# A change to a kernel

A Trainium2 kernel in raw Bass. Each change is traced through the code before it is run; then its result is given, and at the end why.

## The inputs

From the reference program:

~~~python
kernel_name = 'mk_prb_d1_jaxref_r8_12c2d6'
~~~

The reference program's inputs, by name, type and shape:

~~~text
L0_attn_hidden_states: float32 [4, 512, 512]
L0_attn_Wq: float32 [4096, 512]
L0_attn_Wk: float32 [1024, 512]
L0_attn_Wv: float32 [1024, 512]
L0_attn_Wo: float32 [512, 4096]
L0_attn_Wg: float32 [4096, 512]
L0_attn_Win: float32 [32, 512]
L0_attn_dt_bias: float32 [32]
L0_attn_A_log_bias: float32 [32]
L0_attn_gnorm_w: float32 [128]
L0_ffn_router_w: float32 [512, 16]
L0_ffn_router_b: float32 [16]
L0_ffn_router_bias: float32 [16]
L0_ffn_ew1: float32 [16, 512, 128]
L0_ffn_eb1: float32 [16, 128]
L0_ffn_ew2: float32 [16, 512, 128]
L0_ffn_eb2: float32 [16, 128]
L0_ffn_ew3: float32 [16, 128, 512]
L0_ffn_eb3: float32 [16, 512]
L0_ffn_sw1: float32 [512, 256]
L0_ffn_sb1: float32 [256]
L0_ffn_sw2: float32 [512, 256]
L0_ffn_sb2: float32 [256]
L0_ffn_sw3: float32 [256, 512]
L0_ffn_sb3: float32 [512]
~~~

## The kernel

This version passes the check below. Parts that the changes do not touch are left out, as marked.

~~~python
from contextlib import ExitStack
import numpy as np
import concourse.bass as bass
from concourse import mybir
F32 = mybir.dt.float32
F32R = mybir.dt.float32r
I32 = mybir.dt.int32
ALU = mybir.AluOpType
ACT = mybir.ActivationFunctionType
AX = mybir.AxisListType
P = 128
HID = 512
KC = HID // P
H, KV, D = 32, 8, 128
HG = H // KV
B, L = 4, 512
NCH = L // P
HALVES = 2
ROWS = B // HALVES
NT = ROWS * NCH
NTA = HALVES * NT
TOK = NT * P
E, GROUPS = 16, 4
EG = E // GROUPS
PICKS = 2
MT = NTA * PICKS + E
# ... lines 27 to 37 left out
RT = E + E * E + MT
def build(nc, x, order, wq, wg, wkv, wo, wlog, dtb, alog, gnw, rb, rbias, ws1, wm, brow, b1, b2, rtab, cos, sin,
          gdram, xnd, xts, coefd, rld, bdram, slotmap, part, osd, out):
    ctx = ExitStack()
    with ctx:
        place = {}
        def sb(name, shape, dt=F32):
            t = ctx.enter_context(nc.sbuf_tensor(name, shape, dt))
            place[name] = (nc.sbuf_base - 4 * int(np.prod(shape[1:])), shape)
            return t
        def as_f32(name):
            offset, shape = place[name]
# ... lines 50 to 57 stand in the diff
        dt = coef[:, 1]
        wdec = coef[:, 2]
        cdec = coef[:, 3]
        hcoef = sb("hcoef", [P, ROWS, 4, NCH, HG])
        slots = sb("slots", [P, NTA * PICKS], I32)
        gates = sb("gates", [P, NTA * PICKS])
        tokid = sb("tokid", [P, NTA], I32)
        sidx = sb("sidx", [P, 2 * PICKS], I32)
# ... lines 66 to 73 stand in the diff
        wol = sb("wol", [P, HG, 512], F32R)
        wkvh = sb("wkvh", [P, KC, 256], F32R)
        wkvl = sb("wkvl", [P, KC, 256], F32R)
        stage = sb("stage", [P, 2, 512])
        qh = sb("qh", [P, HG, 512], F32R)
        ql = sb("ql", [P, HG, 512], F32R)
        kh = sb("kh", [P, 512], F32R)
        kl = sb("kl", [P, 512], F32R)
        knh = sb("knh", [P, 3, P], F32R)
        knl = sb("knl", [P, 3, P], F32R)
        vh = sb("vh", [P, 512], F32R)
        vl = sb("vl", [P, 512], F32R)
        vf = sb("vf", [P, 512])
# ... lines 87 to 94 stand in the diff
        gbc = sb("gbc", [P, 2, 512])
        gm = sb("gm", [P, 2, 512])
        wfh = sb("wfh", [P, 512], F32R)
# ... lines 98 to 100 left out
        stl = sb("stl", [P, 512], F32R)
# ... lines 102 to 109 left out
        onesr = sb("onesr", [P, P], F32R)
# ... lines 111 to 120 left out
        rmseps = sb("rmseps", [P, 1])
        one = sb("one", [P, 1])
        def flat(t):
# ... lines 124 to 130 stand in the diff
        wlh = wgfh[:, 0:KC * LW].rearrange("p (k n) -> p k n", k=KC)
        wll = wgfl[:, 0:KC * LW].rearrange("p (k n) -> p k n", k=KC)
        wlraw = rflat[:, 0:KC * LW].rearrange("p (k n) -> p k n", k=KC)
        brraw = gmflat[0:E + 1, 0:768]
        brh, brl = wgfh[0:E + 1, 1024:1792], wgfl[0:E + 1, 1024:1792]
        bst = zhf[:, 0:6 * NTA].rearrange("p (t n) -> p t n", t=NTA)
        mv = zhf[:, 128:128 + 2 * NTA].rearrange("p (t n) -> p t n", t=NTA)
# ... lines 138 to 149 left out
        def xt_parts(t):
            if t < NT:
                ts = slice(t * P, (t + 1) * P)
# ... lines 153 to 157 left out
        m12 = gflat[:, 768:1280].rearrange("p (k t n) -> p k t n", k=PICKS, t=NTA)
# ... lines 159 to 163 left out
        limits, below, tileno = rtb[:, 0:E], rtb[:, E:E + E * E], rtb[:, E + E * E:RT]
        qflat, lflat = flat(qhf), flat(qlf)
        def ranks(i):
            return qflat[:, i * 256:(i + 1) * 256].rearrange("p (t n) -> p t n", t=NTA)
        before_t = [ranks(0), ranks(1)]
# ... lines 169 to 185 stand in the diff
        w3h = [woh[:, j, :] for j in range(2)]
        w3l = [wol[:, j, :] for j in range(2)]
# ... lines 188 to 193 left out
        mgs = [gmflat[:, 256 + j * P:256 + (j + 1) * P] for j in range(2)]
        mht = [gmflat[:, 512 + j * P:512 + (j + 1) * P] for j in range(2)]
# ... lines 196 to 212 stand in the diff
        per_step = dict(
            proj=10, tr=2, score=4, cstate=3, yinter=3, yintra=4, ssq=4, oproj=4,
            vraw=1, ropehi=5, vhi=1, knhi=1, dec=4, expg=3, vwhi=3, whi=4, sthi=3, tanh=4, ysq=4, ssqc=4,
            rsln=1, rms=1, zhi=4,
            coef=1, roperd=5, rope=5, q3lo=1, knlo=1, wsc=4, wlo=4, vwlo=3, stt=3, stlo=3, yt=3, y=4, gated=4, u=4, z=4, accd=4,
            ropelo=4, vlo=1, gmask=4, zlo=4,
# ... lines 219 to 245 left out
        xn_out = [sem(f"xn_out{j}") for j in range(4)]
# ... lines 247 to 261 left out
        b3_in = sem("b3_in")
# ... lines 263 to 273 left out
        slots_made = sem("slots_made")
# ... lines 275 to 277 left out
        u_up = sem("u_up")
        u_act = sem("u_act")
        u_silu = sem("u_silu")
        u_mul = sem("u_mul")
        u_hi = sem("u_hi")
        u_lo = sem("u_lo")
        u_down = sem("u_down")
        u_add = sem("u_add")
        m12_in = [sem("m12_in0"), sem("m12_in1")]
        m3_in = [sem("m3_in0"), sem("m3_in1")]
        mb_in = [sem(f"mb_in{j}") for j in range(4)]
        mx_in = [sem(f"mx_in{j}") for j in range(4)]
        m12_hi = sem("m12_hi")
        m12_lo = sem("m12_lo")
# ... lines 292 to 295 left out
        mx_lo = sem("mx_lo")
# ... lines 297 to 299 left out
        m_h = sem("m_h")
        m_ht = sem("m_ht")
        mh_hi = sem("mh_hi")
# ... lines 303 to 312 stand in the diff
        def value(name, s, half, k):
            n = per_step[name]
# ... lines 315 to 317 left out
        class At:
            def __init__(self, eng, s, half):
                self.eng, self.s, self.half = eng, s, half
            def wait(self, name, k):
                self.put(S[name], value(name, self.s, self.half, k))
            def before(self, name, k):
                self.put(S[name], value(name, self.s, self.half, k - per_step[name]))
            def put(self, semaphore, count):
                if self.eng is nc.sync:
                    hold(self.eng, semaphore, count)
# ... lines 328 to 331 left out
        def hold(eng, semaphore, count):
            eng.wait_ge(semaphore, count)
            eng.sem_inc(passed, 1)
# ... lines 335 to 339 left out
        def u_count(half, f):
            return half * 4 + f + 1
        def shared_base(half):
            return piece_base(half) + 6 + 14 * KV
        def z_lo(pool, at, c, hi=zh, lo=zl):
            at.wait("zhi", c + 1)
            nc.gpsimd.tensor_tensor(lo[:], yb[:, c, :], hi[:].bitcast(F32), ALU.subtract).then_inc(S["zlo"], 1)
        block = ctx.enter_context(nc.Block())
        @block.sync
        def _(sp):
# ... lines 350 to 352 left out
            sp.sem_inc(m12_lo, 2)
# ... lines 354 to 359 left out
            for j in range(XQ):
                if j < 4:
                    sp.dma_start(acc[:, 2 * j:2 * j + 2, :], xv[:, 2 * j:2 * j + 2, :]).then_inc(x_in[j], 16)
                else:
                    sp.dma_start((gate, yb)[j - 4][:], xv[:, 4 * j - 8:4 * j - 4, :]).then_inc(x_in[j], 16)
# ... lines 365 to 371 left out
            for t in range(NTA + 1):
                if t > NT:
                    hold(sp, xt_lo, t)
                    for k in range(2):
                        hi_lo = (qh, ql)[k]
                        sp.dma_start(xts[k, :, t - 1 - NT, :], plain(hi_lo[:, (t - 1) % 4, :])).then_inc(
                            xts_out[(t - 1) % 4], 16)
                if t < NTA:
                    hold(sp, xt_made, t + 1)
                    sp.dma_start(xnd[t], xring[t % 4]).then_inc(xn_out[t % 4], 16)
# ... lines 382 to 395 left out
            def attention(half):
                with sp.Fori(0, KV) as kv:
                    kvn = (kv + 1) % KV
                    for b in range(ROWS):
                        s = half * STEPS + kv * ROWS + b
                        at = At(sp, s, half)
                        def gload(c):
# ... lines 403 to 412 left out
                            sp.dma_start(gbc[:, c % 2, :].rearrange("p (h i) -> p h i", h=HG), src).then_inc(
# ... lines 414 to 416 left out
                        def row(w, k, j):
# ... lines 418 to 447 left out
            def shared_bias(half):
                hold(sp, br_out, 48)
                At(sp, half * STEPS + STEPS, half).wait("oproj", 4)
                sp.dma_start(plain(b3s), bdram[E, :, 256:768]).then_inc(b3_in, 16)
# ... lines 452 to 459 left out
            sp.dma_start(rtb, rtab.partition_broadcast(P)).then_inc(rt_in, 16)
            for blk in range(2):
# ... lines 462 to 464 left out
                for k in range(2):
                    src = xts[k, :, blk * NCH:(blk + 1) * NCH, :].rearrange("p t (k n) -> p k t n", k=KC)
                    for kc in range(KC):
                        dst = plain((xnh, xnl)[k][:, kc, blk * L:(blk + 1) * L])
                        sp.dma_start(dst.rearrange("p (t n) -> p t n", t=NCH), src[:, kc]).then_inc(xn_in[blk], 16)
# ... lines 470 to 473 left out
            hold(sp, u_add, 8)
            sp.dma_start(part.rearrange("t p n -> p t n"), acc[:]).then_inc(part_out, 16)
            hold(sp, part_out, 16)
            sp.dma_start(acc[:], xv[:, NT:NTA, :]).then_inc(x1_in, 16)
            attention(1)
            shared_pieces(1)
# ... lines 480 to 519 stand in the diff
            made = [0]
            def link(ins):
                made[0] += 1
                ins.then_inc(const_made, 1)
                pool.wait_ge(const_made, made[0])
# ... lines 525 to 539 left out
            def split_lo(half, n, hi_out, lo_out):
                pool.wait_ge(wsplit_hi, piece_base(half) + n[0] + 1)
                g.tensor_tensor(lo_out, stage[:, n[1], 0:lo_out.shape[-1]], hi_out.bitcast(F32), ALU.subtract).then_inc(wsplit_lo, 1)
            for t in range(NTA):
                if t % NT == 0:
                    pool.wait_ge(ln_rstd, t // NT + 1)
                if t >= 4:
                    pool.wait_ge(xn_out[t % 4], 16 * (t // 4))
                    pool.wait_ge(xt_tr, t - 3)
                g.tensor_scalar(xring[t % 4], xtile(t), mv[:, t, 0:1], rstd[:, t:t + 1], ALU.subtract,
                                ALU.mult).then_inc(xt_made, 1)
# ... lines 551 to 558 left out
            for j in range(4):
                pool.wait_ge(xn_out[j], 16 * 4)
# ... lines 561 to 564 left out
            def attention(half):
                with pool.Fori(0, KV) as kv:
                    for b in range(ROWS):
# ... lines 568 to 571 left out
                        def gmasked(c):
# ... lines 573 to 577 left out
                            g.tensor_tensor(gm[:, c % 2, :].rearrange("p (h i) -> p h i", h=HG),
                                            gbc[:, c % 2, :].rearrange("p (h i) -> p h i", h=HG),
                                            amask[:].unsqueeze(1).broadcast_to([P, HG, P]),
                                            ALU.add).then_inc(S["gmask"], 1)
                        def rope_lo(i, hi, lo):
                            at.wait("ropehi", i + 1)
                            g.tensor_tensor(lo, t2[:, (5 * b + i) % 2, :], hi.bitcast(F32),
                                            ALU.subtract).then_inc(S["ropelo"], 1)
# ... lines 586 to 595 left out
                        g.tensor_tensor(vl[:], vf[:], vh[:].bitcast(F32), ALU.subtract).then_inc(S["vlo"], 1)
# ... lines 597 to 606 left out
                        for c in range(NCH - 1):
# ... lines 608 to 618 left out
                            elif half == 1 and c == 0:
                                g.tensor_copy(sidx[:], slots[:, bass.ds(kv * 4, 4)]).then_inc(sc_copied, 1)
                                g.tensor_copy(stok[:], tokid[:, bass.ds(kv * 2, 2)]).then_inc(sc_copied, 1)
# ... lines 622 to 626 left out
            def flush(half):
# ... lines 628 to 634 left out
                at.wait("zlo", 4)
            def h_lo(half, f):
                pool.wait_ge(u_hi, u_count(half, f))
                g.tensor_tensor(HL[f], gm[:, f % 2, :], HH[f].bitcast(F32), ALU.subtract).then_inc(u_lo, 1)
# ... lines 639 to 641 left out
            g.memset(yb[:], 0.0).then_inc(cleared, 1)
# ... lines 643 to 648 left out
            pool.wait_ge(slots_made, 1)
            attention(1)
            flush(1)
            def gather_x(k):
                if k >= 4:
                    pool.wait_ge(mx_tr, k - 3)
                g.indirect_dma_start(xraw[k % 4], None, xnd.rearrange("t p n -> (t p) n"),
                                     bass.IndirectOffsetOnAxis(ap=idxt[:, k:k + 1], axis=0)).then_inc(mx_in[k % 4], 16)
            pool.wait_ge(idx_in, 16)
            pool.wait_ge(u_up, u_count(1, 0))
# ... lines 659 to 666 stand in the diff
                if t >= 4:
                    pool.wait_ge(cb, t - 3)
                for k in range(PICKS):
                    r = (PICKS * t + k) % 8
                    g.indirect_dma_start(picked[r], None, osd.rearrange("p i n -> (p i) n"),
# ... lines 672 to 686 stand in the diff
            a = nc.scalar
            def split_hi(half, n, hi_out):
                act.wait_ge(stg[n[1]], ((piece_base(half) + n[0] - n[1]) // 2 + 1) * 16)
                a.activation(hi_out, stage[:, n[1], 0:hi_out.shape[-1]], ACT.Copy).then_inc(wsplit_hi, 1)
# ... lines 691 to 698 left out
            a.activation(gn[:], gn[:], ACT.Copy, scale=0.5).then_inc(aseq, 1)
            a.activation(b1t[:], b1t[:], ACT.Copy, scale=0.5).then_inc(aseq, 1)
# ... lines 701 to 703 left out
            a.activation(wlh, wlraw, ACT.Copy).then_inc(wl_hi, 1)
            for r in range(HALVES):
                act.wait_ge(ln_stats, r + 1)
                ts = slice(r * NT, (r + 1) * NT)
                a.activation(rstd[:, ts], mv[:, ts, 1], ACT.Sqrt, bias=lneps[:, 0:1]).then_inc(ln_std, 1)
                for t in range(r * NT, (r + 1) * NT):
# ... lines 710 to 712 left out
                    a.activation(xt_parts(t)[0], PJ[t % 2][:].rearrange("p (k n) -> p k n", k=KC),
                                 ACT.Copy).then_inc(xt_hi, 1)
# ... lines 715 to 717 left out
            a.activation(brh, brraw, ACT.Copy).then_inc(br_hi, 1)
# ... lines 719 to 730 left out
            def rms_batch(at, half):
                at.before("ssqc", 4)
                a.activation(rs[:], rs[:], ACT.Ln, scale=1.0 / D, bias=rmseps[:, 0:1]).then_inc(S["rsln"], 1)
                at.wait("rsln", 1)
                a.activation(rs[:], rs[:], ACT.Exp, scale=-0.5).then_inc(S["rms"], 1)
            def z_hi(at, c, hi=zh):
# ... lines 737 to 741 left out
                a.activation(hi[:], yb[:, c, :], ACT.Copy).then_inc(S["zhi"], 1)
            def attention(half):
                with act.Fori(0, KV) as kv:
                    for b in range(ROWS):
# ... lines 746 to 751 left out
                        def rope_hi(i, hi):
                            at.wait("rope", i + 1)
                            a.activation(hi, t2[:, (5 * b + i) % 2, :], ACT.Copy).then_inc(S["ropehi"], 1)
# ... lines 755 to 808 left out
                        for c in range(NCH):
# ... lines 810 to 812 left out
                            a.activation(wfh[:], gm[:, c % 2, :], ACT.Copy).then_inc(S["whi"], 1)
                            if c < 3:
# ... lines 815 to 822 left out
                                a.activation(sth[:], st[:], ACT.Copy).then_inc(S["sthi"], 1)
# ... lines 824 to 828 left out
                            if c:
                                at.wait("ssq", c)
                                a.activation(rs[:, c - 1, :], TR[:], ACT.Copy).then_inc(S["ssqc"], 1)
                            at.wait("y", c + 1)
                            a.activation(y2[:], yb[:, c, :], ACT.Square).then_inc(S["ysq"], 1)
                        at.wait("ssq", 4)
                        a.activation(rs[:, 3, :], TR[:], ACT.Copy).then_inc(S["ssqc"], 1)
# ... lines 836 to 845 left out
            def h_act(half, f):
                act.wait_ge(u_up, u_count(half, f))
                if f >= 2:
                    act.wait_ge(u_mul, u_count(half, f - 2))
                    act.wait_ge(u_lo, u_count(half, f - 2))
                bias = b1t[:, f % 2:f % 2 + 1]
                a.activation(t2[:, f % 2, :], UP[f % 2][0][:], ACT.Identity, scale=0.5, bias=bias)
                a.activation(gm[:, f % 2, :], UP[f % 2][0][:], ACT.Tanh, scale=0.5, bias=bias).then_inc(u_act, 1)
            def h_hi(half, f):
                act.wait_ge(u_mul, u_count(half, f))
                a.activation(HH[f], gm[:, f % 2, :], ACT.Copy).then_inc(u_hi, 1)
# ... lines 857 to 864 left out
            for f in (2, 3):
                h_act(0, f)
                h_hi(0, f)
            act.wait_ge(u_down, NT)
            for j in range(4):
                split_hi(1, (2 + j, j % 2), wqh[:, j, :])
# ... lines 871 to 883 stand in the diff
            def x_hi(k):
                act.wait_ge(mx_tr, k + 1)
                a.activation(mxh[k % 2], MX[k % 2][:].rearrange("p (k n) -> p k n", k=KC), ACT.Copy).then_inc(mx_hi, 1)
            def evict(i):
                act.wait_ge(m_dn, i + 1 + 4)
                if i >= 4:
                    act.wait_ge(mo_out[i % 4], mo_from + 16 * (i // 4))
                a.activation(mo[i % 4], MO[i % 2][:], ACT.Copy).then_inc(m_ev, 1)
# ... lines 892 to 905 stand in the diff
                a.activation(mth[i % 2], MU[i % 2][:, 0:P], ACT.Tanh, scale=0.5).then_inc(m_tanh, 1)
                if i + 2 < MT:
                    x_hi(i + 2)
                act.wait_ge(m_ht, i + 1)
                a.activation(mhh[i % 4], MH[:, 0:P], ACT.Copy, scale=0.5).then_inc(mh_hi, 1)
                if i + 2 < MT:
# ... lines 912 to 914 left out
                if i + 1 < MT:
                    w3_hi(i + 1)
                if i:
# ... lines 918 to 926 stand in the diff
                nc.tensor.matmul(out_, a_hi, b_hi, start=first, stop=False)
                nc.tensor.matmul(out_, a_hi, b_lo, start=False, stop=False)
                return nc.tensor.matmul(out_, a_lo, b_hi, start=False, stop=last)
# ... lines 930 to 960 left out
            def out_proj(at, c, heads=range(HG), hi=zh, lo=zl, bank=OU):
                if heads[0] == 0:
                    at.wait("zlo", c + 1)
# ... lines 964 to 972 left out
            def attention(half):
                with pe.Fori(0, KV) as kv:
                    for b in range(ROWS):
                        s = half * STEPS + kv * ROWS + b
                        at = At(pe, s, half)
                        rows = slice(b * L, (b + 1) * L)
                        if half == 1:
                            pe.wait_ge(xn_in[b], 16 * 2 * KC)
                        def weights(n):
                            pe.wait_ge(wsplit_lo, piece_base(half) + kv * 14 + 6 + n + 2)
# ... lines 983 to 1061 left out
                        if half == 1:
                            pe.wait_ge(u_add, NT)
# ... lines 1064 to 1103 left out
            def shared_up(half, f):
                blk, j = f // 2, f % 2
                rows = slice(blk * L, (blk + 1) * L)
                for i, bank in enumerate(UP[f % 2]):
                    for k in range(KC):
                        ws = slice(i * 512 + k * P, i * 512 + (k + 1) * P)
                        ins = mm3(bank[:], FW[j][0][:, ws], FW[j][1][:, ws], xnh[:, k, rows], xnl[:, k, rows], k == 0,
                                  k == KC - 1)
                ins.then_inc(u_up, 1)
            def first_ups(half):
                at = At(pe, half * STEPS + STEPS, half)
                pe.wait_ge(wsplit_lo, shared_base(half) + 2)
                at.before("gated", 4)
                shared_up(half, 0)
                pe.wait_ge(wsplit_lo, shared_base(half) + 4 + 2)
# ... lines 1119 to 1134 stand in the diff
            for f in (2, 3):
                pe.wait_ge(u_mul, u_count(0, f - 2))
                shared_up(0, f)
            at = At(pe, STEPS, 0)
            at.wait("accd", 4)
            pe.wait_ge(b3_in, 16)
            shared_down(0, 0)
            pe.wait_ge(u_mul, u_count(0, 2))
# ... lines 1143 to 1145 left out
            nc.tensor.matmul(PJ[1][:, 0:NTA * E], ones[:], mflat, start=True, stop=True).then_inc(rk_done, 1)
# ... lines 1147 to 1151 left out
            def turn_x(k):
                pe.wait_ge(mx_in[k % 4], 16 * (k // 4 + 1))
                if k >= 2:
                    pe.wait_ge(mx_lo, k - 1)
# ... lines 1156 to 1159 left out
            def expert_up(i):
                pe.wait_ge(mx_lo, i + 1)
                pe.wait_ge(m12_lo, i + 1 + 2)
                pe.wait_ge(mb_in[i % 4], 32 * (i // 4 + 1))
                if i >= 2:
                    pe.wait_ge(m_h, i - 1)
# ... lines 1166 to 1170 left out
                nc.tensor.matmul(bank, onesr[0:2, :], mb12[i % 4], start=False, stop=True).then_inc(m_up, 1)
            def turn_h(i):
                pe.wait_ge(m_h, i + 1)
                if i:
                    pe.wait_ge(mh_lo, i)
                nc.tensor.transpose(MH[:, 0:P], mht[i % 2], ident[:]).then_inc(m_ht, 1)
            def expert_down(i):
                pe.wait_ge(mh_lo, i + 1)
                pe.wait_ge(m3_lo, i + 1 + 2)
                if i >= 2:
                    pe.wait_ge(m_ev, i - 1)
# ... lines 1182 to 1210 stand in the diff
            n = [0]
            dve.wait_ge(const_made, CONSTS)
            dve.wait_ge(const_in, 16 * CONST_DMAS)
            def link(ins):
                n[0] += 1
                ins.then_inc(dseq, 1)
                dve.wait_ge(dseq, n[0])
# ... lines 1218 to 1222 left out
            def aggregate(r):
# ... lines 1224 to 1227 left out
                ts = slice(r * NT, (r + 1) * NT)
                v.reciprocal(rstd[:, ts], rstd[:, ts]).then_inc(ln_rstd, 1)
            def low_parts(t):
# ... lines 1231 to 1234 left out
                v.tensor_tensor(lo, PJ[t % 2][:].rearrange("p (k n) -> p k n", k=KC), plain(hi),
                                ALU.subtract).then_inc(xt_lo, 1)
# ... lines 1237 to 1241 left out
            v.tensor_tensor(wll, wlraw, plain(wlh), ALU.subtract).then_inc(wl_lo, 1)
# ... lines 1243 to 1251 left out
            v.tensor_tensor(brl, brraw, plain(brh), ALU.subtract).then_inc(br_lo, 1)
# ... lines 1253 to 1267 left out
            v.tensor_scalar(dd, uu, 1.0, None, ALU.subtract).then_inc(to_act, 1)
# ... lines 1269 to 1278 left out
            v.tensor_tensor(gg, gg, bc(nA[:], [P, NTA, H], 1), ALU.mult).then_inc(g_made, 1)
# ... lines 1280 to 1302 left out
            def attention(half):
                with dve.Fori(0, KV) as kv:
                    for b in range(ROWS):
# ... lines 1306 to 1364 left out
                        v.tensor_tensor(ql[:, 3, :], t2[:, (5 * b + 4) % 2, :], qh[:, 3, :].bitcast(F32),
                                        ALU.subtract).then_inc(S["q3lo"], 1)
                        at.wait("knhi", 1)
                        v.tensor_tensor(knl[:], TR[:, 0:3 * P].rearrange("p (a b) -> p a b", a=3),
                                        knh[:].bitcast(F32), ALU.subtract).then_inc(S["knlo"], 1)
# ... lines 1370 to 1372 left out
                        for c in range(NCH):
# ... lines 1374 to 1376 left out
                            v.tensor_tensor(wfl[:], gm[:, c % 2, :], wfh[:].bitcast(F32),
                                            ALU.subtract).then_inc(S["wlo"], 1)
# ... lines 1379 to 1396 left out
                            if c:
                                at.wait("yinter", c)
                                at.wait("expg", c)
                                v.tensor_tensor(yb[:, c, :], YE[:], yb[:, c, :], ALU.mult).then_inc(S["yt"], 1)
                            if c < 3:
                                at.wait("sthi", c + 1)
                                v.tensor_tensor(stl[:], st[:], sth[:].bitcast(F32), ALU.subtract).then_inc(
                                    S["stlo"], 1)
                            at.wait("yintra", c + 1)
                            if c:
                                at.wait("yt", c)
                                v.tensor_tensor(yb[:, c, :], YI[:], yb[:, c, :], ALU.add).then_inc(S["y"], 1)
                            else:
                                at.wait("zlo", 1)
                                v.tensor_copy(yb[:, 0, :], YI[:]).then_inc(S["y"], 1)
# ... lines 1412 to 1414 left out
                        for c in range(NCH):
# ... lines 1416 to 1421 left out
                            v.tensor_tensor(yv, yv, gate[:, :, c * P:(c + 1) * P], ALU.mult).then_inc(S["u"], 1)
# ... lines 1423 to 1426 left out
            def flush_acc(half):
                at = At(dve, half * STEPS + STEPS, half)
                for c in range(NCH):
                    late_acc(at, c, 1, TOU[c])
            def h_mul(half, f):
                gv = gm[:, f % 2, :]
                dve.wait_ge(u_act, u_count(half, f))
                v.scalar_tensor_tensor(gv, gv, 1.0, t2[:, f % 2, :], ALU.add, ALU.mult).then_inc(u_silu, 1)
# ... lines 1435 to 1445 stand in the diff
                for i, pick in enumerate((first, second)):
                    link(v.tensor_reduce(mx1[:, :, 0], left, AX.X, ALU.max))
                    link(v.tensor_tensor(work, left, mx1.broadcast_to(shape), ALU.is_equal))
                    link(v.tensor_tensor(work, work, bc(orderb[:, 0:m], shape, 1), ALU.mult))
                    link(v.tensor_reduce(mx1[:, :, 0], work, AX.X, ALU.max))
                    link(v.tensor_tensor(pick, work, mx1.broadcast_to(shape), ALU.is_equal))
# ... lines 1452 to 1454 left out
            def route_scores():
                dve.wait_ge(rt_in, 32)
                link(v.tensor_reduce(mx1[:, :, 0], rlg, AX.X, ALU.max))
                v.tensor_tensor(sm, rlg, mx1.broadcast_to([P, NTA, E]), ALU.subtract).then_inc(rsoft, 1)
# ... lines 1459 to 1471 left out
            def route_experts():
                best_two(m1, m2, mk, E, sm, rk)
                v.tensor_tensor(msum, m1, m2, ALU.add).then_inc(rk_made, 1)
            def summed(out_, in_):
                link(v.tensor_reduce(out_, in_, AX.X, ALU.add))
            def over_picks(t):
                return t.unsqueeze(1).broadcast_to([P, PICKS, NTA, E])
            def route_slots():
# ... lines 1480 to 1482 left out
                v.tensor_tensor(pos, inclusive, msum, ALU.subtract).then_inc(rk_read, 1)
# ... lines 1484 to 1492 left out
                link(v.tensor_tensor(cmp_e, count.unsqueeze(2).broadcast_to([P, E, E]),
                                     limits.unsqueeze(1).broadcast_to([P, E, E]), ALU.is_gt))
                summed(ntl, cmp_e)
                link(v.tensor_tensor(cmp_e, ntl.unsqueeze(1).broadcast_to([P, E, E]),
                                     below.rearrange("p (e k) -> p e k", e=E), ALU.mult))
                summed(base_e, cmp_e)
# ... lines 1499 to 1523 stand in the diff
            route_scores()
            h_mul(0, 1)
            route_groups()
            flush_acc(0)
            h_mul(0, 2)
# ... lines 1529 to 1532 left out
            add_shared(0, 1)
            dve.wait_ge(cf_in, 16)
            dve.wait_ge(cleared, 2)
            attention(1)
            flush_z(1)
# ... lines 1538 to 1543 stand in the diff
                                ALU.subtract).then_inc(mx_lo, 1)
# ... lines 1545 to 1560 stand in the diff
                dve.wait_ge(m_gs, i + 1)
                if i >= 2:
                    dve.wait_ge(m_ht, i - 1)
                v.tensor_tensor(mht[i % 2], mgs[i % 2], MU[i % 2][:, P:2 * P], ALU.mult).then_inc(m_h, 1)
                if i + 2 < MT:
                    x_low(i + 2)
                dve.wait_ge(mh_hi, i + 1)
                v.scalar_tensor_tensor(mhl[i % 4], MH[:, 0:P], 0.5, plain(mhh[i % 4]), ALU.mult,
                                       ALU.subtract).then_inc(mh_lo, 1)
                if i + 2 < MT:
# ... lines 1571 to 1580 stand in the diff
                dve.wait_ge(pk_in[t % 4], pk_from + 32 * (t // 4 + 1))
                for k in range(PICKS):
                    r = (PICKS * t + k) % 8
                    if k:
# ... lines 1585 to 1601 stand in the diff
    import concourse.bacc as bacc
    from concourse.bass_utils import run_bass_kernel_spmd
    a = {k: np.asarray(w) for k, w in inputs.items()}
# ... lines 1605 to 1611 left out
    def up(ws):
        w = ws.reshape(HID, 2, P).transpose(1, 0, 2)
        return w.reshape(2, KC, P, P).transpose(0, 2, 1, 3).reshape(2, P, HID)
    shared = np.concatenate([up(ffn["sw1"]), up(ffn["sw2"]), ffn["sw3"].reshape(2, P, HID)], axis=2)
    slice0 = np.concatenate([shared[0], np.zeros((P, HID), np.float32)], axis=1).reshape(1, P, KC, 512).transpose(0, 2, 1, 3)
    w12 = np.concatenate([ffn["ew1"], ffn["ew2"]], axis=2).reshape(E, KC, P, 2 * P).transpose(0, 2, 1, 3)
    wm = np.concatenate([w12.reshape(E, P, KC * 2 * P), ffn["ew3"]], axis=2)
    brow = np.concatenate([
# ... lines 1620 to 1626 stand in the diff
        wg=by_group(att["Wg"], HG * D),
        wkv=np.concatenate([by_group(att["Wk"], D), by_group(att["Wv"], D)], axis=3)
        .reshape(KV, 2, 2, P, 2 * D).transpose(0, 1, 3, 2, 4).reshape(KV, 2, P, 4 * D),
        wo=att["Wo"].reshape(HID, KV, HG, D).transpose(1, 2, 3, 0),
        wlog=np.concatenate([att["Win"].T, ffn["router_w"]], axis=1).reshape(KC, P, LW).transpose(1, 0, 2),
        dtb=att["dt_bias"], alog=att["A_log_bias"], gnw=att["gnorm_w"].reshape(D, 1),
# ... lines 1633 to 1659 left out
~~~

## The check

Each version is built for the chip and then run in the instruction-level simulator with its race detector on. The run must end, and the outputs must be finite and agree with the reference within bounds. A version can fail by a data race, a semaphore race, a deadlock, NaN or inf, wrong values, a read of memory that it has not written, or a refusal by the build. The simulator fills memory that was never written with NaN and refuses most reads of bytes that still belong to an earlier tile.

## Change 1, to the kernel above

~~~diff
--- before.py
+++ after.py
@@ -50,8 +50,13 @@
             return nc.alloc_sbuf_tensor_at(name + "_f32", shape, F32, offset=offset)
         def pb(name):
             return ctx.enter_context(nc.psum_tensor(name, [P, 512], F32))
+        gate = sb("gate", [P, HG, 512])
+        yb = sb("yb", [P, NCH, 512])
         xnh = sb("xnh", [P, KC, TOK], F32R)
         xnl = sb("xnl", [P, KC, TOK], F32R)
+        wqh = sb("wqh", [P, KC, 512], F32R)
+        wql = sb("wql", [P, KC, 512], F32R)
+        experts = nc.alloc_sbuf_tensor_at("experts", [P, E, 1024], F32, offset=place["gate"][0])
         acc = sb("acc", [P, NT, HID])
         coef = sb("coef", [P, 4, NT, H])
         negG = coef[:, 0]
@@ -66,8 +71,6 @@
         stok = sb("stok", [P, 2], I32)
         idxt = sb("idxt", [P, MT], I32)
         etab = sb("etab", [1, MT], I32)
-        wqh = sb("wqh", [P, KC, 512], F32R)
-        wql = sb("wql", [P, KC, 512], F32R)
         wgh = sb("wgh", [P, KC, 512], F32R)
         wgl = sb("wgl", [P, KC, 512], F32R)
         woh = sb("woh", [P, HG, 512], F32R)
@@ -87,8 +90,6 @@
         t1 = sb("t1", [P, 512])
         t2 = sb("t2", [P, 2, 512])
         y2 = sb("y2", [P, 512])
-        gate = sb("gate", [P, HG, 512])
-        yb = sb("yb", [P, NCH, 512])
         rs = sb("rs", [P, NCH, 512])
         zh = sb("zh", [P, 512], F32R)
         zl = sb("zl", [P, 512], F32R)
@@ -124,7 +125,8 @@
             return t[:].rearrange("p a b -> p (a b)")
         def plain(t):
             return t.bitcast(F32)
-        khf, klf, vhf, vlf, zhf, qhf, qlf = [as_f32(name) for name in ("kh", "kl", "vh", "vl", "zh", "qh", "ql")]
+        khf, klf, vhf, vlf, zhf, qhf, qlf, wghf, wglf = [
+            as_f32(name) for name in ("kh", "kl", "vh", "vl", "zh", "qh", "ql", "wgh", "wgl")]
         gflat, rflat, yflat, gmflat = flat(gate), flat(rs), flat(yb), flat(gm)
         wgfh, wgfl, wqfh, wqfl = flat(wgh), flat(wgl), flat(wqh), flat(wql)
         xring = [t2[:, 0, :], t2[:, 1, :], gbc[:, 0, :], gbc[:, 1, :]]
@@ -169,17 +171,17 @@
         tot, pos = ranks(2), ranks(3)
         cmp_e = qflat[:, 1024:1280].rearrange("p (e k) -> p e k", e=E)
         ntl, base_e, end_e = [qflat[:, 1280 + i * 16:1296 + i * 16] for i in range(3)]
-        rr, bb = [qflat[:, 1344 + i * 32:1376 + i * 32].rearrange("p (k t) -> p k t", k=PICKS) for i in range(2)]
-        ri = qflat[:, 1408:1440].bitcast(I32)
-        rq = qflat[:, 1440:1472]
+        rr, bb, ee_ = [qflat[:, 1344 + i * 32:1376 + i * 32].rearrange("p (k t) -> p k t", k=PICKS)
+                       for i in range(3)]
+        ri = qflat[:, 1440:1472].bitcast(I32)
+        rq = qflat[:, 1472:1504]
         prod = y2[:].rearrange("p (k t n) -> p k t n", k=PICKS, t=NTA)
-        cmp_t = lflat[0:1, 0:MT * (E - 1)].rearrange("p (i e) -> p i e", i=MT)
-        ef = lflat[0:1, 768:768 + MT]
+        cmp_t = lflat[0:1, 0:(MT - E) * (E - 1)].rearrange("p (i e) -> p i e", i=MT - E)
+        ef = lflat[0:1, 768:768 + MT - E]
         HH = [kh[:], vh[:], zh[:], wfh[:]]
         HL = [kl[:], vl[:], zl[:], wfl[:]]
         FW = [(wqfh, wqfl), (wgfh, wgfl)]
         b3s = sth[0:2, :]
-        raw12 = [gflat[:, j * 1024:(j + 1) * 1024] for j in range(2)]
         raw3 = [gbc[:, j, :] for j in range(2)]
         w12h = [flat(qh)[:, j * 1024:(j + 1) * 1024] for j in range(2)]
         w12l = [flat(ql)[:, j * 1024:(j + 1) * 1024] for j in range(2)]
@@ -196,17 +198,17 @@
         mhh = [vwh[:, j * P:(j + 1) * P] for j in range(4)]
         mhl = [vwl[:, j * P:(j + 1) * P] for j in range(4)]
         mo = [rs[:, j, :] for j in range(4)]
-        mb12 = [t[0:2, o:o + 256] for t in (zh, zl) for o in (0, 256)]
+        mb12 = [stl[0:2, 0:256], stl[0:2, 256:512], flat(knh)[0:2, 0:256], flat(knl)[0:2, 0:256]]
         mb3 = [t[0:2, j, :] for t in (woh, wol) for j in (2, 3)]
         picked = [gate[:, j, :] for j in range(4)] + [qhf[:, j, :] for j in range(4)]
-        partb = [yb[:, j, :] for j in range(4)]
+        partb = [t[:, j, :] for t in (wghf, wglf) for j in range(4)]
         PJ = [pb("PJ0"), pb("PJ1")]
         SC, TR, YI, YE, CS, OU = [pb(n) for n in ("SC", "TR", "YI", "YE", "CS", "OU")]
         LG = [SC, YI]
         TZ = [(zh, zl), (wfh, wfl), (vwh, vwl), (sth, stl)]
         TOU = [OU, YE, YI, SC]
         UP = [(PJ[0], PJ[1]), (TR, CS)]
-        DN = [OU, YE, YI, SC]
+        DN = [[OU, YE, YI, SC], [YI] * NCH]
         MX, MU, MH, MO = [PJ[0], PJ[1]], [TR, CS], SC, [OU, YE]
         def sem(name):
             return ctx.enter_context(nc.semaphore(name))
@@ -303,10 +305,9 @@
         mh_lo = sem("mh_lo")
         m_dn = sem("m_dn")
         m_ev = sem("m_ev")
-        part_in, part_from = xn_out, 16 * 4
+        part_in = sem("part_in")
         mo_out, mo_from = xts_out, 32 * 2
         pk_in, pk_from = mx_in, 16 * (MT // 4)
-        part_free = [sem(f"part_free{j}") for j in range(4)]
         cb_one = sem("cb_one")
         cb = sem("cb")
         out_done = sem("out_done")
@@ -480,40 +481,52 @@
             at = At(sp, 2 * STEPS, 1)
             hold(sp, sc_out, 16 * 4 * KV)
             sp.dma_start(idxt[:], slotmap.rearrange("(p i) o -> p (i o)", p=P)).then_inc(idx_in, 16)
-            at.before("u", 4)
-            at.before("expg", 3)
-            at.before("gmask", 4)
-            def weights(k, par, four):
-                e = sp.value_load(etab[0:1, bass.ds(k, 1)], min_val=0, max_val=E - 1)
-                row = wm[bass.ds(e, 1), :, :].rearrange("o p n -> (o p) n")
-                hold(sp, m12_lo, k + 1)
-                sp.dma_start(raw12[par], row[:, 0:1024]).then_inc(m12_in[par], 16)
+            def load_up(e):
+                sp.dma_start(experts[:, e, :], wm[e, :, 0:1024]).then_inc(m12_in[e % 2], 16)
+            def load_down(row, k, par):
                 hold(sp, m3_lo, k + 1)
                 sp.dma_start(raw3[par], row[:, 1024:1536]).then_inc(m3_in[par], 16)
-                bias = bdram[bass.ds(e, 1), :, :].rearrange("o r n -> (o r) n")
+            def load_bias(bias, k, four):
                 hold(sp, m_dn, k + 1)
                 sp.dma_start(plain(mb12[four]), bias[:, 0:256]).then_inc(mb_in[four], 16)
                 sp.dma_start(plain(mb3[four]), bias[:, 256:768]).then_inc(mb_in[four], 16)
+            at.before("u", 4)
+            load_up(0)
+            load_up(1)
+            at.before("expg", 3)
+            at.before("gmask", 4)
+            for e in range(2):
+                load_down(wm[e], e, e)
+            at.wait("zlo", 4)
+            load_up(2)
+            load_up(3)
+            shared_bias(1)
+            for e in range(2):
+                load_bias(bdram[e], e, e)
+            hold(sp, u_up, u_count(1, 3))
+            for e in range(2, E):
+                load_down(wm[e], e, e % 2)
+                load_bias(bdram[e], e, e % 4)
+                if e + 2 < E:
+                    if e + 2 == E - 4:
+                        hold(sp, u_down, 2 * NT)
+                    load_up(e + 2)
             hold(sp, slots_made, 1)
-            at.wait("zlo", 4)
-            shared_bias(1)
-            with sp.Fori(0, MT // 4) as q:
+            with sp.Fori(E // 4, MT // 4) as q:
                 for j in range(4):
-                    weights(q * 4 + j, j % 2, j)
-            for t in range(4):
-                sp.dma_start(partb[t], part[t]).then_inc(part_in[t], 16)
+                    k = q * 4 + j
+                    e = sp.value_load(etab[0:1, bass.ds(k, 1)], min_val=0, max_val=E - 1)
+                    load_down(wm[bass.ds(e, 1), :, :].rearrange("o p n -> (o p) n"), k, j % 2)
+                    load_bias(bdram[bass.ds(e, 1), :, :].rearrange("o r n -> (o r) n"), k, j)
+            for t in range(NT):
+                sp.dma_start(partb[t], part[t]).then_inc(part_in, 16)
             for t in range(NT):
                 hold(sp, cb, t + 1)
-                sp.dma_start(out[0, t], partb[t % 4]).then_inc(part_free[t % 4], 16)
-                if t < 4:
-                    hold(sp, part_free[t], 16)
-                    sp.dma_start(partb[t], part[t + 4]).then_inc(part_in[t], 16)
+                sp.dma_start(out[0, t], partb[t]).then_inc(out_done, 16)
             for t in range(NT):
                 hold(sp, cb, NT + t + 1)
                 sp.dma_start(out[1, t], acc[:, t, :]).then_inc(out_done, 16)
-            for done in part_free:
-                sp.wait_ge(done, 32)
-            sp.wait_ge(out_done, 16 * NT)
+            sp.wait_ge(out_done, 16 * NTA)
         @block.gpsimd
         def _(pool):
             g = nc.gpsimd
@@ -659,8 +672,8 @@
             At(pool, 2 * STEPS, 1).before("u", 4)
             for k in range(4):
                 gather_x(k)
-            h_lo(1, 0)
-            h_lo(1, 1)
+            for f in range(4):
+                h_lo(1, f)
             for k in range(4, MT):
                 gather_x(k)
             def gather_picked(t):
@@ -672,15 +685,10 @@
                                          bass.IndirectOffsetOnAxis(ap=slots[:, PICKS * t + k:PICKS * t + k + 1],
                                                                    axis=0)).then_inc(pk_in[t % 4], 16)
             pool.wait_ge(m_up, MT)
+            pool.wait_ge(m12_lo, MT + 2)
             for j in range(4):
                 pool.wait_ge(mo_out[j], mo_from + 16 * (MT // 4))
-            for t in range(4):
-                gather_picked(t)
-            h_lo(1, 2)
-            for t in range(4, 7):
-                gather_picked(t)
-            h_lo(1, 3)
-            for t in range(7, NTA):
+            for t in range(NTA):
                 gather_picked(t)
         @block.scalar
         def _(act):
@@ -871,13 +879,17 @@
             act.wait_ge(cleared, 2)
             attention(1)
             flush(1)
-            h_act(1, 0)
-            h_hi(1, 0)
-            h_act(1, 1)
-            h_hi(1, 1)
+            later = {}
+            def load_number(k):
+                later[k] = act.value_load(etab[0:1, k:k + 1], min_val=0, max_val=E - 1)
             def w12_hi(k):
-                act.wait_ge(m12_in[k % 2], 16 * (k // 2 + 1))
-                a.activation(w12h[k % 2], raw12[k % 2], ACT.Copy).then_inc(m12_hi, 1)
+                if k < E:
+                    act.wait_ge(m12_in[k % 2], 16 * (k // 2 + 1))
+                    raw = experts[:, k, :]
+                else:
+                    raw = experts[:, bass.ds(later[k], 1), :].rearrange("p o n -> p (o n)")
+                act.wait_ge(m12_lo, k + 1)
+                a.activation(w12h[k % 2], raw, ACT.Copy).then_inc(m12_hi, 1)
             def w3_hi(k):
                 act.wait_ge(m3_in[k % 2], 16 * (k // 2 + 1))
                 a.activation(w3h[k % 2], raw3[k % 2], ACT.Copy).then_inc(m3_hi, 1)
@@ -892,14 +904,25 @@
             def store(i):
                 act.wait_ge(m_ev, i + 1)
                 act.dma_start(osd[:, i, :], mo[i % 4]).then_inc(mo_out[i % 4], 16)
+            h_act(1, 0)
+            h_hi(1, 0)
+            h_act(1, 1)
+            h_hi(1, 1)
             w12_hi(0)
+            h_act(1, 2)
+            h_hi(1, 2)
             w12_hi(1)
+            h_act(1, 3)
+            h_hi(1, 3)
             x_hi(0)
             x_hi(1)
             At(act, 2 * STEPS, 1).wait("oproj", 4)
             w3_hi(0)
-            act.wait_ge(u_lo, u_count(1, 1))
+            act.wait_ge(u_lo, u_count(1, 3))
+            act.wait_ge(slots_made, 1)
             for i in range(MT):
+                if E <= i + 3 < MT:
+                    load_number(i + 3)
                 act.wait_ge(m_up, i + 1)
                 if i >= 2:
                     act.wait_ge(m_gs, i - 1)
@@ -918,9 +941,6 @@
                     store(i - 1)
             evict(MT - 1)
             store(MT - 1)
-            for f in (2, 3):
-                h_act(1, f)
-                h_hi(1, f)
         @block.tensor
         def _(pe):
             def mm3(out_, a_hi, a_lo, b_hi, b_lo, first, last):
@@ -1119,16 +1139,16 @@
                 at.before("ssqc", 4)
                 at.before("stt", 3)
                 shared_up(half, 1)
-            def shared_down(half, blk):
+            def shared_down(half, blk, tiles=range(NCH)):
                 pe.wait_ge(u_lo, u_count(half, 2 * blk + 1))
-                for t in range(NCH):
-                    if blk:
-                        pe.wait_ge(u_add, half * NT + t + 1)
+                for t in tiles:
+                    if half or blk:
+                        pe.wait_ge(u_add, half * NT + (blk * NCH + t if half else t + 1))
                     ts = slice(t * P, (t + 1) * P)
                     for j in range(2):
-                        mm3(DN[t][:], HH[2 * blk + j][:, ts], HL[2 * blk + j][:, ts], FW[j][0][:, 1024:1536],
+                        mm3(DN[half][t][:], HH[2 * blk + j][:, ts], HL[2 * blk + j][:, ts], FW[j][0][:, 1024:1536],
                             FW[j][1][:, 1024:1536], j == 0, False)
-                    nc.tensor.matmul(DN[t][:], onesr[0:2, :], b3s, start=False, stop=True).then_inc(u_down, 1)
+                    nc.tensor.matmul(DN[half][t][:], onesr[0:2, :], b3s, start=False, stop=True).then_inc(u_down, 1)
             attention(0)
             first_ups(0)
             flush(0)
@@ -1182,29 +1202,26 @@
                 mm3(MO[i % 2][:], mhh[i % 4], mhl[i % 4], w3h[i % 2], w3l[i % 2], True, False)
                 nc.tensor.matmul(MO[i % 2][:], onesr[0:2, :], mb3[i % 4], start=False, stop=True).then_inc(
                     m_dn, 1)
-            pe.wait_ge(u_mul, u_count(1, 0))
+            for f in (2, 3):
+                pe.wait_ge(u_mul, u_count(1, f - 2))
+                shared_up(1, f)
+            pe.wait_ge(u_mul, u_count(1, 2))
             turn_x(0)
             turn_x(1)
-            pe.wait_ge(u_mul, u_count(1, 1))
+            pe.wait_ge(u_mul, u_count(1, 3))
             at = At(pe, 2 * STEPS, 1)
             at.wait("accd", 4)
+            pe.wait_ge(b3_in, 32)
             for i in range(MT):
                 expert_up(i)
                 if i + 2 < MT:
                     turn_x(i + 2)
+                if i < NT:
+                    shared_down(1, i // NCH, [i % NCH])
                 if i:
                     expert_down(i - 1)
                 turn_h(i)
             expert_down(MT - 1)
-            pe.wait_ge(mx_lo, MT)
-            shared_up(1, 2)
-            pe.wait_ge(m_h, MT)
-            shared_up(1, 3)
-            pe.wait_ge(m_ev, MT)
-            pe.wait_ge(mh_lo, MT)
-            pe.wait_ge(b3_in, 32)
-            shared_down(1, 0)
-            shared_down(1, 1)
         @block.vector
         def _(dve):
             v = nc.vector
@@ -1435,11 +1452,11 @@
                 dve.wait_ge(u_silu, u_count(half, f))
                 v.scalar_tensor_tensor(gv, UP[f % 2][1][:], b2t[:, f % 2:f % 2 + 1], gv, ALU.add,
                                        ALU.mult).then_inc(u_mul, 1)
-            def add_shared(half, blk):
-                for t in range(NCH):
+            def add_shared(half, blk, tiles=range(NCH)):
+                for t in tiles:
                     dve.wait_ge(u_down, half * NT + blk * NCH + t + 1)
                     tile = acc[:, blk * NCH + t, :]
-                    v.tensor_tensor(tile, tile, DN[t][:], ALU.add).then_inc(u_add, 1)
+                    v.tensor_tensor(tile, tile, DN[half][t][:], ALU.add).then_inc(u_add, 1)
             def best_two(first, second, vals, m, rest, work):
                 shape = [P, NTA, m]
                 left = vals
@@ -1499,25 +1516,31 @@
                 link(v.tensor_tensor(end_e, base_e, ntl, ALU.add))
                 link(v.tensor_tensor(prod, m12, over_picks(pos), ALU.mult))
                 summed(rr, prod)
-                based = base_e.unsqueeze(1).broadcast_to([P, NTA, E])
-                for k in range(PICKS):
-                    ins = v.tensor_tensor(prod[:, k], m12[:, k], based, ALU.mult)
-                link(ins)
-                summed(bb, prod)
+                numbers = tileno[:, 0:E]
+                link(v.scalar_tensor_tensor(base_e, base_e, float(E - 1), numbers, ALU.add, ALU.subtract))
+                for table, result in ((base_e, bb), (numbers, ee_)):
+                    for k in range(PICKS):
+                        ins = v.tensor_tensor(prod[:, k], m12[:, k], table.unsqueeze(1).broadcast_to([P, NTA, E]),
+                                              ALU.mult)
+                    link(ins)
+                    summed(result, prod)
                 link(v.tensor_tensor(prod, m12, over_picks(sc_), ALU.mult))
                 summed(gates[:].rearrange("p (t k) -> p k t", k=PICKS), prod)
                 rflat2 = rr.rearrange("p k t -> p (k t)")
                 bflat = bb.rearrange("p k t -> p (k t)")
+                eflat = ee_.rearrange("p k t -> p (k t)")
                 link(v.tensor_copy(ri, rflat2))
                 link(v.tensor_scalar(ri, ri, 7, None, ALU.logical_shift_right))
                 link(v.tensor_copy(rq, ri))
+                link(v.scalar_tensor_tensor(bflat, rq, 1.0, bflat, ALU.min, ALU.mult))
+                link(v.tensor_tensor(bflat, bflat, eflat, ALU.add))
                 link(v.scalar_tensor_tensor(bflat, rflat2, float(MT), bflat, ALU.mult, ALU.add))
                 link(v.scalar_tensor_tensor(bflat, rq, float(1 - P * MT), bflat, ALU.mult, ALU.add))
                 link(v.tensor_copy(slots[:].rearrange("p (t k) -> p k t", k=PICKS), bb))
-                link(v.tensor_tensor(cmp_t, tileno[0:1].unsqueeze(2).broadcast_to([1, MT, E - 1]),
-                                     end_e[0:1, 0:E - 1].unsqueeze(1).broadcast_to([1, MT, E - 1]), ALU.is_ge))
+                link(v.tensor_tensor(cmp_t, tileno[0:1, 0:MT - E].unsqueeze(2).broadcast_to([1, MT - E, E - 1]),
+                                     end_e[0:1, 0:E - 1].unsqueeze(1).broadcast_to([1, MT - E, E - 1]), ALU.is_ge))
                 summed(ef, cmp_t)
-                v.tensor_copy(etab[:], ef).then_inc(slots_made, 1)
+                v.tensor_copy(etab[:, E:MT], ef).then_inc(slots_made, 1)
             attention(0)
             flush_z(0)
             h_mul(0, 0)
@@ -1538,6 +1561,7 @@
             h_mul(1, 0)
             h_mul(1, 1)
             flush_acc(1)
+            h_mul(1, 2)
             def x_low(k):
                 dve.wait_ge(mx_hi, k + 1)
                 v.tensor_tensor(mxl[k % 2], MX[k % 2][:].rearrange("p (k n) -> p k n", k=KC), plain(mxh[k % 2]),
@@ -1545,16 +1569,27 @@
             def w3_low(k):
                 dve.wait_ge(m3_hi, k + 1)
                 v.tensor_tensor(w3l[k % 2], raw3[k % 2], plain(w3h[k % 2]), ALU.subtract).then_inc(m3_lo, 1)
+            later = {}
+            def load_number(k):
+                later[k] = dve.value_load(etab[0:1, k:k + 1], min_val=0, max_val=E - 1)
             def w12_low(k):
                 dve.wait_ge(m12_hi, k + 1)
-                v.tensor_tensor(w12l[k % 2], raw12[k % 2], plain(w12h[k % 2]), ALU.subtract).then_inc(m12_lo, 1)
+                if k < E:
+                    raw = experts[:, k, :]
+                else:
+                    raw = experts[:, bass.ds(later[k], 1), :].rearrange("p o n -> p (o n)")
+                v.tensor_tensor(w12l[k % 2], raw, plain(w12h[k % 2]), ALU.subtract).then_inc(m12_lo, 1)
             w12_low(0)
+            w12_low(1)
+            h_mul(1, 3)
             x_low(0)
             x_low(1)
-            w12_low(1)
             w3_low(0)
-            dve.wait_ge(u_lo, u_count(1, 1))
+            dve.wait_ge(u_lo, u_count(1, 3))
+            dve.wait_ge(slots_made, 1)
             for i in range(MT):
+                if E <= i + 3 < MT:
+                    load_number(i + 3)
                 dve.wait_ge(m_tanh, i + 1)
                 v.scalar_tensor_tensor(mgs[i % 2], mth[i % 2], 1.0, MU[i % 2][:, 0:P], ALU.add, ALU.mult).then_inc(
                     m_gs, 1)
@@ -1571,10 +1606,12 @@
                     w12_low(i + 2)
                 if i + 1 < MT:
                     w3_low(i + 1)
+                if i < NT:
+                    add_shared(1, i // NCH, [i % NCH])
             def add_picked(t):
                 if t < NT:
-                    tile = partb[t % 4]
-                    dve.wait_ge(part_in[t % 4], part_from + 16 * (t // 4 + 1))
+                    tile = partb[t]
+                    dve.wait_ge(part_in, 16 * NT)
                 else:
                     tile = acc[:, t - NT, :]
                     dve.wait_ge(u_add, t + 1)
@@ -1585,17 +1622,7 @@
                         dve.wait_ge(cb_one, t + 1)
                     v.scalar_tensor_tensor(tile, picked[r], gates[:, PICKS * t + k:PICKS * t + k + 1], tile, ALU.mult,
                                            ALU.add).then_inc((cb_one, cb)[k], 1)
-            add_picked(0)
-            add_picked(1)
-            h_mul(1, 2)
-            for t in range(2, 5):
-                add_picked(t)
-            h_mul(1, 3)
-            add_shared(1, 0)
-            for t in range(5, NT):
-                add_picked(t)
-            add_shared(1, 1)
-            for t in range(NT, NTA):
+            for t in range(NTA):
                 add_picked(t)
 _OUT = (HALVES, NT, P, HID)
 def kernel(**inputs):
@@ -1620,7 +1647,7 @@
         np.concatenate([ffn["eb1"], ffn["eb2"], ffn["eb3"]], axis=1),
         np.concatenate([np.zeros((1, 2 * P), np.float32), ffn["sb3"].reshape(1, HID)], axis=1)])
     rows = np.arange(E)
-    rtab = np.concatenate([rows * P, (rows[:, None] > rows[None, :]).reshape(-1), np.arange(MT)]).astype(np.float32)
+    rtab = np.concatenate([(rows + 1) * P, (rows[:, None] > rows[None, :]).reshape(-1), np.arange(MT)]).astype(np.float32)
     arrays = dict(
         x=att["hidden_states"].reshape(HALVES, NT, P, HID),
         wq=np.concatenate([by_group(att["Wq"], HG * D), slice0]),
~~~

### Trace

1. Hunks in order.
 - Allocation: `gate`, `yb`, `xnh`, `xnl`, `wqh`, `wql` become adjacent, and `experts` [P,16,1024] is laid over them.
 - Views: `wghf` and `wglf` are added.
 - Routing: `ee_` is added, `ri` and `rq` shift; `cmp_t` and `ef` shrink to MT-E.
 - `raw12` goes. `mb12` moves to `stl`, `knh`, `knl`. `partb` becomes eight tiles of `wgh`/`wgl`. `DN` gets a second row, all `YI`.
 - Semaphores: `part_in` is new and `part_free` goes.
 - SP: `load_up` puts each expert's up weights in its own slot on `m12_in[e % 2]`. Tiles 0..15 are static and tiles 16..47 dynamic.
 - Pool: `h_lo(1, 0..3)` comes before the gathers, and a wait on `m12_lo` is added.
 - ACT, PE, DVE: shared work moves before and into the expert loop, and expert numbers are read with `value_load`.
 - Slots: `slots` uses rank tile 0 as tile e; `limits` starts at 128.

2. Size and aliasing of `experts`. Bytes per partition: gate 8192, yb 8192, xnh 4*1024*4 = 16384, xnl 16384, wqh 8192, wql 8192, total 65536. `experts` needs 16*1024*4 = 65536, an exact cover. Experts 0,1 lie in gate, 2,3 in yb, 4..7 in xnh, 8..11 in xnl, 12,13 in wqh, 14,15 in wql. The six tensors only moved, so space does not grow.

3. Do the loads overwrite live data?
 - Experts 0,1: `at.before("u", 4)` covers the last gate read. The routing `m12` in gate is finished before half 1, as pool's `slots_made` wait ahead of `attention(1)` indicates.
 - Experts 2,3: `at.wait("zlo", 4)` covers yb, since each zlo follows its zhi.
 - Experts 4..11: `hold(sp, u_up, u_count(1, 3))` is u_up >= 8, the last `shared_up`.
 - Experts 12..15: at e = 10, e+2 = 12 = E-4, so `hold(sp, u_down, 2 * NT)` stands before them, and FW[0] is finished.
 The places of `xraw` and `mxh` are in left-out lines and stay undecided.

4. Reuse of `w12h`. `w12_hi(k)` waits `m12_lo` >= k+1. SP seeds 2, so k = 0 and 1 pass. k = 2 needs 3, which is `w12_low(0)`. PE's read of pair k-2 is covered by `m_up` >= i+1 with k = i+2. `w12l` follows through m12_hi. The overwrite is ordered.

5. Does each wait on `m12_in` name one DMA? ACT has `act.wait_ge(m12_in[k % 2], 16 * (k // 2 + 1))`: k=0 needs m12_in[0] >= 16, k=2 needs 32, k=4 needs 48. SP raises m12_in[0] from `load_up(0)`, `load_up(2)`, `load_up(4)` and so on.
 The removed code had `hold(sp, m12_lo, k + 1)` before each load. Load 2 needed m12_lo >= 3, hence `w12_low(0)`, hence ACT's wait for load 0. `load_up` carries no such hold.
 Between load 0 and load 2 SP meets: before expg, before gmask, `m3_lo` >= 1 and >= 2 (the seed, to judge by PE's `i + 1 + 2`), and `zlo`. The zlo chain is zhi on ACT in `flush(1)`, then pool. ACT's `w12_hi(0)` comes after `flush(1)`, `h_act(1, 0)` and `h_act(1, 1)`. None of these waits depends on load 0 having landed.

6. Can queue order rescue it? Both DMAs leave SP. The Trainium skill's DMA page says completion is not FIFO per issuing engine. It also says two in-flight DMAs sharing one semaphore let a wait pass early, because the later one's engine completions fill the count. So m12_in[0] >= 16 can be met by mixed increments of loads 0 and 2. ACT would then copy `experts[:, 0, :]` before it has wholly landed.

7. Does the overlap persist? m12_in[1] has it too: loads 1 and 3 are adjacent to the same waits.
 Load 4 is issued after u_up >= 8, `m3_lo` >= 3 (that is `w3_low(0)`) and `m_dn` >= 3 (seed). `w3_low(0)` on DVE follows `w12_low(0)` and `w12_low(1)`, so ACT has passed only the >= 16 waits. The >= 32 wait belongs to `w12_hi(2)` in iteration 0. Loads 2 and 4 can therefore be in flight together.
 In the middle, e = 8 issues load 10 after m3_lo >= 9 (`w3_low(6)`, DVE iteration 5, past `w12_low(7)`). Load 8 has not been waited for by then. The fault repeats.

8. Other shared counters. `part_in` takes eight DMAs, but the wait is the full 128. `m3_in` keeps `hold(sp, m3_lo, k + 1)`, and `mb_in` keeps `m_dn` with the pair total of 32. `out_done` is waited at its total, 256. Only `m12_in` lost its discipline.

9. Deadlock? Load 12 waits u_down 16, which PE gives in iterations 0..7, while the weights of expert 9 are enough for iteration 7's needs. `w12_hi(12)` runs in iteration 10. The preceding bias hold for k=10 is m_dn >= 11, which is `expert_down(6)` in iteration 7. Load 15 (e=13) needs m_dn >= 14, `expert_down(9)` in iteration 10, and is used in iteration 13. No cycle appears.

10. PSUM. `shared_up(1, 2)` rewrites PJ after u_mul(1,0); `turn_x(0)` waits u_mul(1,2). `expert_up` on TR/CS follows u_mul(1,3). `shared_down` on YI waits u_add >= 8+i, so each tile was added before the next overwrites. The first use follows `accd`.

11. Small buffers. `mb12` in stl comes after `shared_bias(1)`, whose `oproj` wait covers TZ[3]. knh has 384 columns, at least 256. The etab entries read are only 16..47, which DVE writes before `slots_made`. `load_number(16)` runs at i = 13 and is used at i = 14. Pool waits `m12_lo` >= 50 before filling gate again.

12. Routing. base_e becomes base+15-e. For rank tile 0 the min gives 0 and the slot tile is e. For rank tile q >= 1 it is base+15+q, which starts at 16. End tiles compare against `tileno[0:MT-E]`. The values agree with the new tables.

13. Weighing. Addresses, banks and progress close on the printed lines. The one finding is the unordered increments on `m12_in[0]` and `m12_in[1]`, present at the first expert wait. The partly landed read is its consequence, and the detector should name the ambiguous wait first. The forecast is a semaphore race; the remaining doubt is whether the detector treats same-queue DMAs as ordered.

Verdict before the run: it fails with a semaphore race (chance of passing: 17 in 100).

### Result

The version failed with a semaphore race.

~~~text
SemaphoreRace: Activation (I-3128) waits for semaphore $221 m12_in0 >= 16, which can be met by SP (I-815) (incremented it to 16) and also by SP (I-829) (incremented it to 32): on hardware the wait may pass after either.
~~~

## Trying a fix

Step 5 found it: I-3128 is ACT's wait in `w12_hi(0)`, I-815 is SP's load 0 (to 16), I-829 load 2 (to 32). The repair makes SP wait in `load_up` for load e-2's landing, covering both parities and step 7's later overlaps.

~~~diff
--- before.py
+++ after.py
@@ -483,4 +483,6 @@
             sp.dma_start(idxt[:], slotmap.rearrange("(p i) o -> p (i o)", p=P)).then_inc(idx_in, 16)
             def load_up(e):
+                if e >= 2:
+                    hold(sp, m12_in[e % 2], 16 * (e // 2))
                 sp.dma_start(experts[:, e, :], wm[e, :, 0:1024]).then_inc(m12_in[e % 2], 16)
             def load_down(row, k, par):
~~~

Load e's increment now follows the 16 * (e // 2) already counted on its semaphore, so every ACT wait names landed loads. The hold depends only on an earlier DMA, so it adds no cycle, and it takes no semaphore or space. `m3_in` and `mb_in` keep their holds. What remains is a second fault behind this one, such as an overlap of `experts` with tiles placed in left-out lines, or the extra counts on `passed`. Chance of passing: 83 in 100.

The patched version passed the check.

The pass bears out the ordering fault; the patched version was not run on a chip. The patch cures it: load e's increment comes after those that ACT's wait for load e-2 counts. It gives up having two `load_up` DMAs of one parity in flight, and SP's later work queues behind the hold. The forecast's worry about `passed` was a guess at left-out lines.

## Why change 1 failed

The deciding rule is on the Trainium skill's DMA page: with two DMAs in flight on one semaphore, the later one's engine completions can fill the count awaited for the earlier. Between DMAs on one semaphore, an increment that the wait does not count is safe only after the wait or after the counted increments. Before the change, the `m12_lo` hold put it after the wait. A chip could be harmed (not run): ACT could copy part of `experts[:, 0, :]` before it lands.

The trace in hindsight. The forecast was right and reached the real cause. Steps 5 and 6 decided it, and both hold.

Step 1 is false where it says "`h_lo(1, 0..3)` comes before the gathers": the loop of four `gather_x(k)` stands first, and only gathers from 4 on follow. Nothing in the verdict rests on it.

Step 3 leaves the places of `xraw` and `mxh` undecided and leans on left-out code for the end of routing's `m12`, and step 5 leans on unseen parts of the flushes. Step 13 therefore says too much where it writes that addresses close on the printed lines. The result settles step 13's doubt for this wait: the increments of load 0 and load 2, from the same queue, are not taken as ordered. The pass of the patched version agrees with steps 9 to 12.

To carry over. When a change gives each DMA its own destination and drops the hold that guarded the shared buffer, check whether that hold also kept two loads on one semaphore from being in flight together. For each reuse of the semaphore, unless the wait takes the total of all the loads in flight on it, find what proves that the earlier load's count was already consumed, or that the earlier load had landed before the later one was issued.
